# A change to a kernel

A Trainium2 kernel in Tile. Each change is traced through the code before it is run; then its result is given, and at the end why.

## The inputs

From the reference program:

~~~python
kernel_name = 'mk_recurrent_d2_jaxref_r4_040c70'
~~~

The reference program's inputs, by name, type and shape:

~~~text
L0_attn_x: float32 [1, 2048, 512]
L0_attn_Wk: float32 [512, 512]
L0_attn_Wv: float32 [512, 512]
L0_attn_Wr: float32 [512, 512]
L0_attn_Wo: float32 [512, 512]
L0_attn_tm_k: float32 [1, 1, 512]
L0_attn_tm_v: float32 [1, 1, 512]
L0_attn_tm_r: float32 [1, 1, 512]
L0_attn_time_decay: float32 [512]
L0_attn_time_first: float32 [512]
L0_attn_ln_g: float32 [512]
L0_attn_ln_b: float32 [512]
L0_ffn_gate_w: float32 [2, 512]
L0_ffn_w_gate: float32 [2, 2048, 512]
L0_ffn_w_up: float32 [2, 2048, 512]
L0_ffn_w_down: float32 [2, 512, 2048]
L1_attn_Wq_sem: float32 [512, 512]
L1_attn_Wk_sem: float32 [512, 128]
L1_attn_Wq_geo: float32 [512, 512]
L1_attn_Wk_geo: float32 [512, 128]
L1_attn_Wv: float32 [512, 256]
L1_attn_Wo: float32 [1024, 512]
L1_attn_logit_scale: float32 [16]
L1_ffn_shared_w1: float32 [2, 512, 352]
L1_ffn_shared_b1: float32 [2, 352]
L1_ffn_shared_w2: float32 [2, 352, 512]
L1_ffn_shared_b2: float32 [2, 512]
L1_ffn_routed_w1: float32 [16, 512, 352]
L1_ffn_routed_b1: float32 [16, 352]
L1_ffn_routed_w2: float32 [16, 352, 512]
L1_ffn_routed_b2: float32 [16, 512]
L1_ffn_centroids: float32 [16, 512]
L1_ffn_bias: float32 [16]
~~~

## The kernel

This version passes the check below. Parts that the changes do not touch are left out, as marked.

~~~python
from contextlib import ExitStack
import concourse.bass as bass
import concourse.tile as tile
from concourse import mybir
from concourse.masks import make_identity
from concourse._compat import with_exitstack
F32 = mybir.dt.float32
AF = mybir.ActivationFunctionType
ALU = mybir.AluOpType
AX = mybir.AxisListType
PSUM = bass.MemoryType.PSUM
P = 128
T = 2048
D = 512
NT = T // P
NC = D // P
TB = 512
NTB = T // TB
EPS = 1e-5
E0 = 2
FF = 2048
NQ = 4
FQ = FF // NQ
NFQ = FQ // P
RB = 256
NRB = T // RB
VEC = ("tm_k", "tm_v", "tm_r", "decay", "first", "ln_g", "ln_b")
H = 16
HKV = 4
DH = 32
DV = 64
MB = 64
LW = 256
REMOTE = T - LW
NBLK = REMOTE // MB
KP = 32
KA = KP + LW
MASKED = -1.0e9
PADDED = -2.0e9
FULL = (0, 14, 15)
ROPE_BASE = 10000.0
NR = 16
NS = 2
NE = NR + NS
KR = 4
F1 = 352
FCH = (128, 128, 96)
def bc(ap, axis, shape):
    return ap.unsqueeze(axis).to_broadcast(shape)
@with_exitstack
def tile_kernel(ctx: ExitStack, tc: tile.TileContext, a: dict):
    nc = tc.nc
    const = ctx.enter_context(tc.tile_pool(name="const", bufs=1))
    big = ctx.enter_context(tc.tile_pool(name="big", bufs=1))
    small = ctx.enter_context(tc.tile_pool(name="small", bufs=4))
    xres = big.tile([P, NT, D], F32, name="xres")
    acc = big.tile([P, NT, D], F32, name="acc")
    xT = big.tile([P, NC, T + 1], F32, name="xT")
    ident = const.tile([P, P], F32, name="ident")
    make_identity(nc, ident)
    eps = const.tile([P, 1], F32, name="eps")
    nc.vector.memset(eps, EPS)
    vecs = const.tile([P, len(VEC), NC], F32, name="vecs")
    nc.scalar.dma_start(out=vecs, in_=a["vecs"])
    gate0_w = const.tile([P, NC, E0], F32, name="gate0_w")
    nc.scalar.dma_start(out=gate0_w, in_=a["gate0"])
    cent = const.tile([P, NC, NR], F32, name="cent")
    nc.scalar.dma_start(out=cent, in_=a["cent"])
    rbias = const.tile([P, NR], F32, name="rbias")
    nc.scalar.dma_start(out=rbias, in_=a["rbias"].partition_broadcast(P))
    b1 = const.tile([P, NE, len(FCH)], F32, name="b1")
    nc.scalar.dma_start(out=b1, in_=a["b1"])
    wt0 = const.tile([P, NT, E0], F32, name="wt0")
    gall = const.tile([P, NT, 32], F32, name="gall")
    def vec(name, c):
        i = VEC.index(name)
        return vecs[:, i, c : c + 1]
    def norm_stats(src, n):
        mv = small.tile([P, n, 2], F32, tag=f"mv{n}", name="mv")
        for i in range(n):
            st = small.tile([P, 6], F32, tag="bnst", name="st")
            nc.vector.bn_stats(out=st, in_=src[:, i, :])
            nc.vector.bn_aggr(out=mv[:, i, :], in_=st)
        rstd = small.tile([P, n], F32, tag=f"rstd{n}", name="rstd")
        nc.scalar.activation(rstd, mv[:, :, 1], AF.Sqrt, bias=eps)
        nc.vector.reciprocal(out=rstd, in_=rstd)
        return mv, rstd
    def transposed(pool, src, dst):
        tp = pool.tile([P, NC, P], F32, tag="tp", name="tp")
        for c in range(NC):
            nc.tensor.transpose(tp[:, c, :], src[:, c * P : (c + 1) * P], ident)
        nc.scalar.copy(dst, tp)
    nc.vector.memset(xT[:, :, 0:1], 0.0)
    for i in range(0, NT, 4):
        nc.sync.dma_start(
            out=xres[:, i : i + 4, :],
            in_=a["x"][i * P : (i + 4) * P, :].rearrange("(n p) d -> p n d", p=P),
        )
    with tc.tile_pool(name="n0", bufs=3) as n0, tc.tile_pool(
        name="n0ps", bufs=3, space=PSUM
    ) as n0ps, tc.tile_pool(name="n0g", bufs=1, space=PSUM) as n0g:
        lg = n0g.tile([P, NT, E0], F32, name="lg")
        for i in range(0, NT, 4):
            mv, rstd = norm_stats(xres[:, i : i + 4, :], 4)
            for j in range(4):
                xn = n0.tile([P, D], F32, tag="xn", name="xn")
                nc.vector.tensor_scalar(
                    out=xn, in0=xres[:, i + j, :], scalar1=mv[:, j, 0:1],
                    scalar2=rstd[:, j : j + 1], op0=ALU.subtract, op1=ALU.mult,
                )
                t0 = 1 + (i + j) * P
# ... lines 112 to 117 left out
        m = n0.tile([P, NT], F32, tag="m", name="m")
        nc.vector.tensor_reduce(out=m, in_=lg, axis=AX.X, op=ALU.max)
        pr = n0.tile([P, NT, E0], F32, tag="pr", name="pr")
# ... lines 121 to 133 left out
    rwp = rw.enter_context(tc.tile_pool(name="rwkv_w", bufs=1))
    wk = rwp.tile([P, NC, D], F32, name="wk")
    wv = rwp.tile([P, NC, D], F32, name="wv")
    wr = rwp.tile([P, NC, D], F32, name="wr")
    wo = rwp.tile([P, NC, D], F32, name="wo")
    with tc.tile_pool(name="f0w", bufs=2) as f0w, tc.tile_pool(
        name="f0h", bufs=2
    ) as f0h, tc.tile_pool(name="f0s", bufs=3) as f0s, tc.tile_pool(
        name="f0ps", bufs=3, space=PSUM
    ) as f0ps, tc.tile_pool(name="f0y", bufs=2, space=PSUM) as f0y:
        def load0(e, q):
            wg = f0w.tile([P, NC, FQ], F32, tag="wg", name="wg")
            wu = f0w.tile([P, NC, FQ], F32, tag="wu", name="wu")
            wd = f0w.tile([P, NFQ, D], F32, tag="wd", name="wd")
            nc.sync.dma_start(out=wg, in_=a["w_gate"][e, q])
            nc.sync.dma_start(out=wu, in_=a["w_up"][e, q])
            nc.sync.dma_start(out=wd, in_=a["w_down"][e, q])
            return wg, wu, wd
        def hidden0(w, tb):
            wg, wu, _ = w
            cols = slice(1 + tb * TB, 1 + (tb + 1) * TB)
            hT = f0h.tile([P, NFQ, TB], F32, tag="hT", name="hT")
            for f in range(NFQ):
                pg = f0ps.tile([P, TB], F32, tag="pg", name="pg")
                pu = f0ps.tile([P, TB], F32, tag="pu", name="pu")
                for ps, w_ in ((pg, wg), (pu, wu)):
                    for c in range(NC):
                        nc.tensor.matmul(
                            out=ps, lhsT=w_[:, c, f * P : (f + 1) * P],
                            rhs=xT[:, c, cols], start=(c == 0), stop=(c == NC - 1),
                        )
                sg = f0s.tile([P, TB], F32, tag="sg", name="sg")
                nc.scalar.activation(sg, pg, AF.Silu)
                nc.vector.tensor_tensor(out=hT[:, f, :], in0=sg, in1=pu, op=ALU.mult)
            return hT
        def down0(w, e, q, tb, hT):
            for s in range(TB // P):
                t = tb * (TB // P) + s
                py = f0y.tile([P, D], F32, tag="py", name="py")
                for f in range(NFQ):
                    nc.tensor.matmul(
                        out=py, lhsT=hT[:, f, s * P : (s + 1) * P], rhs=w[2][:, f, :],
                        start=(f == 0), stop=(f == NFQ - 1),
                    )
                wt = wt0[:, t, e : e + 1]
                if e == 0 and q == 0:
                    nc.vector.tensor_scalar(
                        out=acc[:, t, :], in0=py, scalar1=wt, scalar2=None, op0=ALU.mult
                    )
                else:
                    nc.vector.scalar_tensor_tensor(
                        out=acc[:, t, :], in0=py, scalar=wt, in1=acc[:, t, :],
                        op0=ALU.mult, op1=ALU.add,
                    )
        pending = None
        for e in range(E0):
            for q in range(NQ):
                w = load0(e, q)
                for tb in range(NTB):
                    hT = hidden0(w, tb)
                    if pending is not None:
                        down0(*pending)
                    pending = (w, e, q, tb, hT)
        down0(*pending)
        for w_, n in ((wk, "Wk"), (wv, "Wv"), (wr, "Wr"), (wo, "Wo")):
            nc.sync.dma_start(out=w_, in_=a[n])
    with tc.tile_pool(name="rc", bufs=1) as rc, tc.tile_pool(
        name="rb", bufs=1
    ) as rb, tc.tile_pool(name="r1", bufs=1) as r1, tc.tile_pool(
        name="rps", bufs=1, space=PSUM
    ) as rps, tc.tile_pool(name="rtp", bufs=1, space=PSUM) as rtp:
        S4 = [P, NC, RB]
        ones = rc.tile([P, P], F32, name="ones")
        nc.vector.memset(ones, 1.0 / D)
        nge = rc.tile([P, NC], F32, name="nge")
        nc.scalar.activation(nge, vecs[:, VEC.index("decay"), :], AF.Exp)
        nc.vector.tensor_scalar(out=nge, in0=nge, scalar1=-1.0, scalar2=None, op0=ALU.mult)
        st_p = rc.tile([P, NC, RB + 1], F32, name="st_p")
        st_a = rc.tile([P, NC, RB + 1], F32, name="st_a")
        st_b = rc.tile([P, NC, RB + 1], F32, name="st_b")
# ... lines 214 to 216 left out
        for b in range(NRB):
            t0 = b * RB
            cur = xT[:, :, 1 + t0 : 1 + t0 + RB]
            prev = xT[:, :, t0 : t0 + RB]
            diff = rb.tile(S4, F32, tag="diff", name="diff")
            nc.gpsimd.tensor_tensor(out=diff, in0=cur, in1=prev, op=ALU.subtract)
            def mixed(tm, w_, tag):
                xm = rb.tile(S4, F32, tag="xm", bufs=2, name="xm")
                for c in range(NC):
                    nc.vector.scalar_tensor_tensor(
                        out=xm[:, c, :], in0=diff[:, c, :], scalar=vec(tm, c),
                        in1=prev[:, c, :], op0=ALU.mult, op1=ALU.add,
                    )
                ps = rps.tile(S4, F32, tag=tag, name=tag)
# ... lines 231 to 238 left out
            k = rb.tile(S4, F32, tag="k", bufs=2, name="k")
            nc.scalar.copy(k, pk)
            ku = r1.tile(S4, F32, tag="ku", name="ku")
# ... lines 242 to 244 left out
            v = rb.tile(S4, F32, tag="v", name="v")
            nc.scalar.copy(v, pv)
            pr = mixed("tm_r", wr, "pkr")
            r = rb.tile(S4, F32, tag="r", name="r")
# ... lines 249 to 259 left out
            ex = r1.tile([P, 4, NC, RB], F32, tag="ex", name="ex")
            e1, e2, f1, f2 = (ex[:, i] for i in range(4))
            qt = r1.tile(S4, F32, tag="qt", name="qt")
# ... lines 263 to 285 left out
            pm = rps.tile([P, RB], F32, tag="pm", name="pm")
# ... lines 287 to 292 left out
            pq = rps.tile([P, RB], F32, tag="pm", name="pq")
# ... lines 294 to 297 left out
            rs = rb.tile([P, RB], F32, tag="rs", name="rs")
# ... lines 299 to 301 left out
            for c in range(NC):
                nc.scalar.activation(
                    num[:, c, :], num[:, c, :], AF.Identity,
                    bias=vec("ln_b", c), scale=vec("ln_g", c),
                )
            y = rb.tile(S4, F32, tag="y", name="y")
            nc.gpsimd.tensor_tensor(out=y, in0=num, in1=r, op=ALU.mult)
            i0 = t0 // P
            n = RB // P
            nc.scalar.activation(acc[:, i0 : i0 + n, :], acc[:, i0 : i0 + n, :], AF.Silu)
            for s in range(n):
                po = rps.tile([P, D], F32, tag="po", name="po")
                for c in range(NC):
                    nc.tensor.matmul(
                        out=po, lhsT=y[:, c, s * P : (s + 1) * P], rhs=wo[:, c, :],
                        start=(c == 0), stop=(c == NC - 1),
                    )
                g = acc[:, i0 + s, :]
                nc.vector.tensor_tensor(out=g, in0=po, in1=g, op=ALU.mult)
                nc.gpsimd.tensor_tensor(
                    out=xres[:, i0 + s, :], in0=xres[:, i0 + s, :], in1=g, op=ALU.add
                )
            mv, rstd = norm_stats(xres[:, i0 : i0 + n, :], n)
            for s in range(n):
                nc.vector.tensor_scalar(
                    out=acc[:, i0 + s, :], in0=xres[:, i0 + s, :], scalar1=mv[:, s, 0:1],
                    scalar2=rstd[:, s : s + 1], op0=ALU.subtract, op1=ALU.mult,
                )
                transposed(rtp, acc[:, i0 + s, :], xT[:, :, t0 + s * P : t0 + (s + 1) * P])
    rw.close()
    aw = ctx.enter_context(tc.tile_pool(name="attn_w", bufs=1))
    wqs = aw.tile([P, NC, H * DH], F32, name="wqs")
    wqg = aw.tile([P, NC, H * DH], F32, name="wqg")
    woa = aw.tile([P, H * DV // P, D], F32, name="woa")
    kw = ExitStack()
    kwp = kw.enter_context(tc.tile_pool(name="attn_kw", bufs=1, side="right"))
    wks = kwp.tile([P, NC, HKV * DH], F32, name="wks")
    wkg = kwp.tile([P, NC, 3 * HKV * DH // 2], F32, name="wkg")
    wva = kwp.tile([P, NC, HKV * DV], F32, name="wva")
    with tc.tile_pool(name="rt", bufs=1) as rt, tc.tile_pool(
        name="rt2", bufs=2
    ) as rt2, tc.tile_pool(name="rtps", bufs=1, space=PSUM) as rtps, tc.tile_pool(
        name="rtps2", bufs=2, space=PSUM
    ) as rtps2:
        b2 = rt.tile([P, D], F32, name="b2")
        nc.sync.dma_start(out=b2, in_=a["b2"])
        gT = rt.tile([P, NT // 4, P], F32, name="gT")
        lower = rt.tile([P, NR, NR], F32, name="lower")
        nc.gpsimd.memset(lower, 1.0)
        nc.gpsimd.affine_select(
            out=lower, in_=lower, compare_op=ALU.is_gt, fill=0.0, base=0,
            pattern=[[1, NR], [-1, NR]], channel_multiplier=0,
        )
        ps = rtps.tile([P, NT, NR], F32, name="ps")
        for i in range(NT):
            for c in range(NC):
                nc.tensor.matmul(
                    out=ps[:, i, :], lhsT=xT[:, c, i * P : (i + 1) * P], rhs=cent[:, c, :],
                    start=(c == 0), stop=(c == NC - 1),
                )
        sc = rt.tile([P, NT, NR], F32, name="sc")
        nc.scalar.activation(sc, ps, AF.Sigmoid)
        nc.vector.tensor_tensor(out=sc, in0=sc, in1=bc(rbias, 1, [P, NT, NR]), op=ALU.add)
        rank = rt.tile([P, NT, NR], F32, name="rank")
        HT = NT // 4
        C4 = [P, HT, NR, NR]
        for j in range(0, NT, HT):
            s = sc[:, j : j + HT, :]
            other, own = bc(s, 2, C4), bc(s, 3, C4)
            cmp = rt2.tile(C4, F32, tag="cmp", name="cmp")
            tie = rt2.tile(C4, F32, tag="tie", name="tie")
            nc.vector.tensor_tensor(out=cmp, in0=other, in1=own, op=ALU.is_gt)
            nc.vector.tensor_tensor(out=tie, in0=other, in1=own, op=ALU.is_equal)
            nc.gpsimd.tensor_tensor(out=tie, in0=tie, in1=bc(lower, 1, C4), op=ALU.mult)
            nc.vector.tensor_tensor(out=cmp, in0=cmp, in1=tie, op=ALU.add)
            nc.vector.tensor_reduce(
                out=rank[:, j : j + HT, :], in_=cmp, axis=AX.X, op=ALU.add
            )
        nc.vector.memset(gall, 0.0)
        nc.vector.memset(gall[:, :, NR : NR + NS], 1.0)
        g = gall[:, :, 0:NR]
        nc.vector.tensor_scalar(out=g, in0=rank, scalar1=float(KR), scalar2=None, op0=ALU.is_lt)
        nc.vector.tensor_tensor(out=g, in0=g, in1=sc, op=ALU.mult)
        tot = rt.tile([P, NT], F32, name="tot")
        nc.vector.tensor_reduce(out=tot, in_=g, axis=AX.X, op=ALU.add)
        nc.vector.tensor_scalar(out=tot, in0=tot, scalar1=1e-8, scalar2=None, op0=ALU.max)
        nc.vector.reciprocal(out=tot, in_=tot)
        nc.vector.tensor_tensor(out=g, in0=g, in1=bc(tot, 2, [P, NT, NR]), op=ALU.mult)
        for j in range(NT // 4):
            tp = rtps2.tile([P, P], F32, tag="tp", name="tp")
            nc.tensor.transpose(
                tp, gall[:, 4 * j : 4 * j + 4, :].rearrange("p n e -> p (n e)"), ident
            )
            nc.scalar.copy(gT[:, j, :], tp)
        for i in range(NT):
            r0 = 32 * (i % 4)
            pb = rtps2.tile([P, D], F32, tag="pb", name="pb")
            nc.tensor.matmul(
                out=pb, lhsT=gT[r0 : r0 + 32, i // 4, :], rhs=b2[r0 : r0 + 32, :],
                start=True, stop=True,
            )
            nc.vector.tensor_tensor(out=acc[:, i, :], in0=pb, in1=acc[:, i, :], op=ALU.add)
    with tc.tile_pool(name="m1w", bufs=3) as m1w, tc.tile_pool(
        name="m1h", bufs=3
    ) as m1h, tc.tile_pool(name="m1ps", bufs=4, space=PSUM) as m1ps, tc.tile_pool(
        name="m1y", bufs=3, space=PSUM
    ) as m1y:
        def load1(e):
            w1 = m1w.tile([P, NC, F1], F32, tag="w1", name="w1")
            w2 = m1w.tile([P, len(FCH), D], F32, tag="w2", name="w2")
            nc.sync.dma_start(out=w1, in_=a["w1"][e])
            nc.sync.dma_start(out=w2, in_=a["w2"][e])
            return w1, w2
        def hidden1(w, e, tb):
            cols = slice(tb * TB, (tb + 1) * TB)
            hT = m1h.tile([P, len(FCH), TB], F32, tag="hT", name="hT")
            for f, n in enumerate(FCH):
                ph = m1ps.tile([P, TB], F32, tag="ph", name="ph")
                for c in range(NC):
                    nc.tensor.matmul(
                        out=ph[0:n, :], lhsT=w[0][:, c, f * P : f * P + n],
                        rhs=xT[:, c, cols], start=(c == 0), stop=(c == NC - 1),
                    )
                nc.scalar.activation(
                    hT[0:n, f, :], ph[0:n, :], AF.Relu, bias=b1[0:n, e, f : f + 1]
                )
            return hT
        def down1(w, e, tb, hT):
            for s in range(TB // P):
                t = tb * (TB // P) + s
                py = m1y.tile([P, D], F32, tag="py", name="py")
                for f, n in enumerate(FCH):
                    nc.tensor.matmul(
                        out=py, lhsT=hT[0:n, f, s * P : (s + 1) * P], rhs=w[1][0:n, f, :],
                        start=(f == 0), stop=(f == len(FCH) - 1),
                    )
                nc.vector.scalar_tensor_tensor(
                    out=acc[:, t, :], in0=py, scalar=gall[:, t, e : e + 1],
                    in1=acc[:, t, :], op0=ALU.mult, op1=ALU.add,
                )
        pending = None
        for e in range(NE):
            w = load1(e)
            for tb in range(NTB):
                hT = hidden1(w, e, tb)
                if pending is not None:
                    down1(*pending)
                pending = (w, e, tb, hT)
        down1(*pending)
# ... lines 451 to 453 left out
        ):
            nc.sync.dma_start(out=w_, in_=a[n])
    ak = ctx.enter_context(tc.tile_pool(name="attn_k", bufs=1))
    k_sem = ak.tile([P, HKV, KA], F32, name="k_sem")
    k_geo = ak.tile([P, 2, 2, KA], F32, name="k_geo")
    kd_sem = ak.tile([P, H, KP], F32, name="kd_sem")
    kd_geo = ak.tile([P, 2, H, KP], F32, name="kd_geo")
    v_pool = ak.tile([P, HKV, 4 * DV], F32, name="v_pool")
    v_loc = ak.tile([P, LW // P, HKV * DV], F32, name="v_loc")
    sm_sem = ak.tile([P, HKV, 4], F32, name="sm_sem")
    sm_geo = ak.tile([P, 2, 8], F32, name="sm_geo")
    m_pool = ak.tile([P, NT, KP], F32, name="m_pool")
    n_pool = ak.tile([P, NT, KP], F32, name="n_pool")
    with tc.tile_pool(name="kp", bufs=1) as kp, tc.tile_pool(
        name="kp2", bufs=2
    ) as kp2, tc.tile_pool(name="kps", bufs=2, space=PSUM) as kps:
        rep = kp.tile([P, 2, 2, P], F32, name="rep")
        nc.scalar.dma_start(out=rep, in_=a["rep"])
        rows = kp.tile([P, 12], F32, name="rows")
        nc.scalar.dma_start(out=rows, in_=a["rows"])
        ls = kp.tile([P, H], F32, name="ls")
        nc.scalar.dma_start(out=ls, in_=a["logit_scale"].partition_broadcast(P))
        nc.scalar.activation(ls, ls, AF.Exp)
        nc.vector.tensor_scalar(
            out=ls, in0=ls, scalar1=DH ** -0.5, scalar2=None, op0=ALU.mult
        )
        nc.vector.tensor_tensor(
            out=sm_sem, in0=ls.rearrange("p (g h) -> p g h", h=4),
            in1=bc(rows[:, 0:4], 1, [P, HKV, 4]), op=ALU.mult,
        )
        nc.vector.tensor_tensor(
            out=sm_geo, in0=ls.rearrange("p (g h) -> p g h", h=8),
            in1=bc(rows[:, 4:12], 1, [P, 2, 8]), op=ALU.mult,
        )
        nc.gpsimd.memset(m_pool, 1.0)
        nc.gpsimd.memset(n_pool, 0.0)
        for t_, fill in ((m_pool, 0.0), (n_pool, MASKED)):
            nc.gpsimd.affine_select(
                out=t_, in_=t_, compare_op=ALU.is_ge, fill=fill, base=1 - MB,
                pattern=[[P, NT], [-MB, KP]], channel_multiplier=1,
# ... lines 494 to 496 left out
        xp = kp.tile([P, NC, 4, KP], F32, name="xp")
# ... lines 498 to 509 left out
        pv = kps.tile([P, HKV * DV], F32, tag="ps", name="pv")
# ... lines 511 to 522 left out
        for j in range(LW // P):
            pl = kps.tile([P, HKV * DV], F32, tag="ps", name="pl")
# ... lines 525 to 531 left out
        wrep = kp.tile([P, NC, HKV, 4, DH], F32, name="wrep")
# ... lines 533 to 536 left out
        for g in range(HKV):
            pk = kps.tile([P, KA], F32, tag="ps", name="pk")
# ... lines 539 to 551 left out
        kg = kp.tile([P, KA], F32, name="kg")
        nc.vector.memset(kg[:, NBLK:KP], 0.0)
        HP = P // 2
        for tb in range(NTB):
            cols = slice(tb * TB, (tb + 1) * TB)
            cs = kp2.tile([P, TB], F32, tag="cs", name="cs")
            sn = kp2.tile([P, TB], F32, tag="sn", name="sn")
            nc.sync.dma_start(out=cs, in_=a["cos"][:, cols])
            nc.sync.dma_start(out=sn, in_=a["sin"][:, cols])
            for w0, tab in ((0, cs), (HP, sn)):
                pg = kps.tile([P, TB], F32, tag="ps", name="pg")
# ... lines 563 to 568 left out
            kr = kp2.tile([P, TB], F32, tag="kr", name="kr")
# ... lines 570 to 582 left out
        for p in range(2):
            for hf in range(2):
                pk = kps.tile([P, KA], F32, tag="ps", name="pk")
# ... lines 586 to 593 left out
    QB = 256
    with tc.tile_pool(name="aq", bufs=1) as aq, tc.tile_pool(
        name="aq2", bufs=2
    ) as aq2, tc.tile_pool(name="as", bufs=2) as as_, tc.tile_pool(
        name="af", bufs=1
    ) as af, tc.tile_pool(name="ps_q", bufs=2, space=PSUM) as ps_q, tc.tile_pool(
        name="ps_s", bufs=2, space=PSUM
    ) as ps_s, tc.tile_pool(name="ps_t", bufs=1, space=PSUM) as ps_t, tc.tile_pool(
        name="ps_o", bufs=1, space=PSUM
    ) as ps_o:
        m_loc = af.tile([P, KA], F32, name="m_loc")
        n_loc = af.tile([P, KA], F32, name="n_loc")
        def softmax(s, heads, keys, neg):
            sh = [P, heads, keys]
            nc.vector.tensor_tensor(out=s, in0=s, in1=bc(neg, 1, sh), op=ALU.add)
            mx = small.tile([P, heads], F32, tag=f"mx{heads}", name="mx")
            nc.vector.tensor_reduce(out=mx, in_=s, axis=AX.X, op=ALU.max)
            nc.vector.tensor_tensor(out=s, in0=s, in1=bc(mx, 2, sh), op=ALU.subtract)
            nc.scalar.activation(s, s, AF.Exp)
            nc.vector.tensor_reduce(out=mx, in_=s, axis=AX.X, op=ALU.add)
            nc.vector.reciprocal(out=mx, in_=mx)
            nc.vector.tensor_tensor(out=s, in0=s, in1=bc(mx, 2, sh), op=ALU.mult)
        def pooled_tile(i, qs, qg, u, oT):
            cols = slice(u * P, (u + 1) * P)
            ps = ps_s.tile([P, H, KP], F32, tag="ps", name="ps")
# ... lines 619 to 629 left out
            s = as_.tile([P, H, KP], F32, tag="s", name="s")
# ... lines 631 to 634 left out
            pt = ps_t.tile([P, HKV, P], F32, tag="pt", name="pt")
# ... lines 636 to 639 left out
            sT = as_.tile([P, HKV, P], F32, tag="sT", name="sT")
            nc.scalar.copy(sT, pt)
            po = ps_o.tile([P, 2 * HKV, P], F32, tag="po", name="po")
# ... lines 643 to 649 left out
        def full_tile(i, qs, qg, u, oT):
# ... lines 651 to 660 left out
            po = ps_o.tile([P, 2 * HKV, P], F32, tag="po", name="po")
            for g in range(HKV):
                qh = af.tile([P, 3, 4, P], F32, tag="qh", name="qh")
# ... lines 664 to 673 left out
                s = af.tile([P, 4, KA], F32, tag="s", name="s")
                for h in range(4):
                    ps = ps_s.tile([P, KA], F32, tag="ps", name="ps")
# ... lines 677 to 684 left out
                sp = af.tile([P, 4, KP], F32, tag="sp", name="sp")
                nc.gpsimd.tensor_copy(sp, s[:, :, 0:KP])
                pt = ps_t.tile([P, HKV, P], F32, tag="pt", name="pt")
                nc.tensor.transpose(pt[:, 0, :], sp.rearrange("p h k -> p (h k)"), ident)
                sT = as_.tile([P, P], F32, tag="spT", name="spT")
                nc.scalar.copy(sT, pt[:, 0, :])
                for h in range(4):
                    pl = ps_t.tile([P, LW // P, P], F32, tag="pt", name="pl")
# ... lines 693 to 695 left out
                    lT = as_.tile([P, LW // P, P], F32, tag="lT", name="lT")
# ... lines 697 to 709 left out
        for b in range(T // QB):
            tc0 = slice(b * QB, (b + 1) * QB)
            cs = aq2.tile([P, QB], F32, tag="cs", name="cs")
            sn = aq2.tile([P, QB], F32, tag="sn", name="sn")
# ... lines 714 to 717 left out
            qs = aq.tile([P, HKV, QB], F32, tag="qs", name="qs")
            for g in range(HKV):
                pq = ps_q.tile([P, QB], F32, tag="pq", name="pq")
# ... lines 721 to 726 left out
            qg = aq.tile([P, 2, 2, QB], F32, tag="qg", name="qg")
            for p in range(2):
                ab = []
                for hf in range(2):
                    pq = ps_q.tile([P, QB], F32, tag="pq", name="pq")
# ... lines 732 to 738 left out
                t1 = aq.tile([P, QB], F32, tag="t1", name="t1")
                t2 = aq.tile([P, QB], F32, tag="t2", name="t2")
# ... lines 741 to 750 left out
            for u in range(n):
                i = b * n + u
                oT = as_.tile([P, 2 * HKV, P], F32, tag="oT", name="oT")
                (full_tile if i in FULL else pooled_tile)(i, qs, qg, u, oT)
                pw = ps_q.tile([P, D], F32, tag="pw", bufs=1, name="pw")
# ... lines 756 to 764 left out
def _arrays(inp):
    import numpy as np
    def get(n):
        return np.asarray(inp[n])
    def kxn(w):
        k, n = w.shape
        return w.reshape(k // P, P, n).transpose(1, 0, 2)
    def cols(v):
        return v.reshape(NC, P).T
    def padded(v, n, axis):
        w = [(0, 0)] * v.ndim
        w[axis] = (0, n - v.shape[axis])
        return np.pad(v, w)
    o = {"x": get("L0_attn_x").reshape(T, D)}
    names = ("tm_k", "tm_v", "tm_r", "time_decay", "time_first", "ln_g", "ln_b")
    o["vecs"] = np.stack([cols(get("L0_attn_" + n).reshape(D)) for n in names], axis=1)
    for n in ("Wk", "Wv", "Wr", "Wo"):
        o[n] = kxn(get("L0_attn_" + n).T)
    o["gate0"] = kxn(get("L0_ffn_gate_w").T)
    for n in ("w_gate", "w_up"):
        w = get("L0_ffn_" + n).reshape(E0, NQ, FQ, NC, P)
        o[n] = w.transpose(0, 1, 4, 3, 2)
    w = get("L0_ffn_w_down").reshape(E0, D, NQ, NFQ, P)
    o["w_down"] = w.transpose(0, 2, 4, 3, 1)
    o["Wq_sem"] = kxn(get("L1_attn_Wq_sem"))
    w = get("L1_attn_Wq_geo").reshape(D, 2, 8, 2, DH // 2)
    o["Wq_geo"] = kxn(w.transpose(0, 1, 3, 2, 4).reshape(D, H * DH))
    o["Wk_sem"] = kxn(get("L1_attn_Wk_sem"))
    w = get("L1_attn_Wk_geo").reshape(D, HKV, 2, DH // 2).transpose(0, 2, 1, 3)
    w = w.reshape(D, HKV * DH)
    o["Wk_geo"] = kxn(np.concatenate([w, w[:, : HKV * DH // 2]], axis=1))
    o["Wv1"] = kxn(get("L1_attn_Wv"))
    o["Wo1"] = kxn(get("L1_attn_Wo"))
    o["logit_scale"] = get("L1_attn_logit_scale")
    def both(n):
        return np.concatenate([get("L1_ffn_routed_" + n), get("L1_ffn_shared_" + n)], axis=0)
    fp = P * len(FCH)
    o["w1"] = both("w1").reshape(NE, NC, P, F1).transpose(0, 2, 1, 3)
    o["w2"] = padded(both("w2"), fp, 1).reshape(NE, len(FCH), P, D).transpose(0, 2, 1, 3)
    o["b1"] = padded(both("b1"), fp, 1).reshape(NE, len(FCH), P).transpose(2, 0, 1)
    o["b2"] = np.tile(padded(both("b2"), 32, 0), (4, 1))
    o["cent"] = kxn(get("L1_ffn_centroids").T)
    o["rbias"] = get("L1_ffn_bias")
    half = DH // 2
    inv = (1.0 / ROPE_BASE ** (np.arange(0, DH, 2, dtype=np.float32) / DH)).astype(np.float32)
    ang = np.arange(T, dtype=np.float32)[None, :] * inv[:, None]
    o["cos"] = np.tile(np.cos(ang), (P // half, 1)).astype(np.float32)
    o["sin"] = np.tile(np.sin(ang), (P // half, 1)).astype(np.float32)
    r = np.arange(P)
    rep = np.zeros((P, 2, 2, P), np.float32)
    for p in range(2):
        for hf in range(2):
            rep[hf * 64 + (2 * p + r // 64) * half + r % half, p, hf, r] = 1.0
    o["rep"] = rep
    o["rows"] = np.concatenate(
        [r[:, None] // DH == np.arange(4), r[:, None] // half == np.arange(8)], axis=1
    ).astype(np.float32)
    return {n: np.ascontiguousarray(v) for n, v in o.items()}
def kernel(**inputs):
    import concourse.bacc as _bacc
    from concourse.bass_utils import run_bass_kernel_spmd as _run
    nc = _bacc.Bacc("TRN2", target_bir_lowering=False, num_devices=1)
    arrays, aps = {}, {}
    for name, v in _arrays(inputs).items():
        arrays[f"in_{name}_dram"] = v
        aps[name] = nc.dram_tensor(
            f"in_{name}_dram", v.shape, mybir.dt.from_np(v.dtype), kind="ExternalInput"
        ).ap()
    aps["out"] = nc.dram_tensor("out_0_dram", (T, D), F32, kind="ExternalOutput").ap()
    with tile.TileContext(nc) as tc:
        tile_kernel(tc, aps)
    res = _run(nc, [arrays], core_ids=[0])
    return res.results[0]["out_0_dram"].reshape(1, T, D)
~~~

## The check

Each version is built for the chip and then run in the instruction-level simulator with its race detector on. The run must end, and the outputs must be finite and agree with the reference within bounds. A version can fail by a data race, a semaphore race, a deadlock, NaN or inf, wrong values, a read of memory that it has not written, or a refusal by the build. The simulator fills memory that was never written with NaN and refuses most reads of bytes that still belong to an earlier tile. Tile gives a tile its slot at its first write; tiles of one tag take their slots in the order in which the code first writes them, while other ready work may be reordered; a deadlock over slots is found when the kernel is built.

## Change 1, to the kernel above

~~~diff
--- before.py
+++ after.py
@@ -5,6 +5,7 @@
 from concourse.masks import make_identity
 from concourse._compat import with_exitstack
 F32 = mybir.dt.float32
+I32 = mybir.dt.int32
 AF = mybir.ActivationFunctionType
 ALU = mybir.AluOpType
 AX = mybir.AxisListType
@@ -45,6 +46,11 @@
 KR = 4
 F1 = 352
 FCH = (128, 128, 96)
+NF1 = len(FCH)
+W1C = NC * F1
+W2C = NF1 * D
+WPC = W1C + W2C + NF1
+NRT = T * KR // P + NR
 def bc(ap, axis, shape):
     return ap.unsqueeze(axis).to_broadcast(shape)
 @with_exitstack
@@ -68,10 +74,17 @@
     nc.scalar.dma_start(out=cent, in_=a["cent"])
     rbias = const.tile([P, NR], F32, name="rbias")
     nc.scalar.dma_start(out=rbias, in_=a["rbias"].partition_broadcast(P))
-    b1 = const.tile([P, NE, len(FCH)], F32, name="b1")
-    nc.scalar.dma_start(out=b1, in_=a["b1"])
+    upper = const.tile([P, P], F32, name="upper")
+    nc.scalar.dma_start(out=upper, in_=a["upper"])
+    slot = const.tile([P, NT, KR], I32, name="slot")
+    gk = const.tile([P, NT, KR], F32, name="gk")
+    tile_e = const.tile([1, NRT], I32, name="tile_e")
     wt0 = const.tile([P, NT, E0], F32, name="wt0")
-    gall = const.tile([P, NT, 32], F32, name="gall")
+    dram = ctx.enter_context(tc.tile_pool(name="rows", bufs=1, space=bass.MemoryType.DRAM))
+    xs = dram.tile([NRT * P, D], F32, name="xs")
+    ys = dram.tile([NRT * P, D], F32, name="ys")
+    zero = const.tile([P, D], F32, name="zero")
+    nc.gpsimd.memset(zero, 0.0)
     def vec(name, c):
         i = VEC.index(name)
         return vecs[:, i, c : c + 1]
@@ -185,10 +198,16 @@
                         out=acc[:, t, :], in0=py, scalar=wt, in1=acc[:, t, :],
                         op0=ALU.mult, op1=ALU.add,
                     )
+        fill = NRT // (E0 * NQ)
         pending = None
         for e in range(E0):
             for q in range(NQ):
                 w = load0(e, q)
+                r0 = (e * NQ + q) * fill * P
+                nc.sync.dma_start(
+                    out=xs[r0 : r0 + fill * P, :].rearrange("(n p) d -> p n d", p=P),
+                    in_=bc(zero, 1, [P, fill, D]),
+                )
                 for tb in range(NTB):
                     hT = hidden0(w, tb)
                     if pending is not None:
@@ -340,18 +359,23 @@
     wva = kwp.tile([P, NC, HKV * DV], F32, name="wva")
     with tc.tile_pool(name="rt", bufs=1) as rt, tc.tile_pool(
         name="rt2", bufs=2
-    ) as rt2, tc.tile_pool(name="rtps", bufs=1, space=PSUM) as rtps, tc.tile_pool(
-        name="rtps2", bufs=2, space=PSUM
-    ) as rtps2:
-        b2 = rt.tile([P, D], F32, name="b2")
-        nc.sync.dma_start(out=b2, in_=a["b2"])
-        gT = rt.tile([P, NT // 4, P], F32, name="gT")
+    ) as rt2, tc.tile_pool(name="rtps", bufs=1, space=PSUM) as rtps:
         lower = rt.tile([P, NR, NR], F32, name="lower")
         nc.gpsimd.memset(lower, 1.0)
         nc.gpsimd.affine_select(
             out=lower, in_=lower, compare_op=ALU.is_gt, fill=0.0, base=0,
             pattern=[[1, NR], [-1, NR]], channel_multiplier=0,
         )
+        sums = rt.tile([P, P], F32, name="sums")
+        nc.vector.memset(sums, 1.0)
+        first = rt.tile([P, NR, NT], F32, name="first")
+        nc.vector.memset(first, 1.0)
+        nc.vector.memset(first[:, :, 0:1], 0.0)
+        steps = rt.tile([P, NT], F32, name="steps")
+        nc.scalar.dma_start(out=steps, in_=a["tile_no"][0:NT].partition_broadcast(P))
+        nc.vector.tensor_scalar(out=steps, in0=steps, scalar1=float(P), scalar2=None, op0=ALU.mult)
+        tno = rt.tile([1, NRT], F32, name="tno")
+        nc.scalar.dma_start(out=tno, in_=a["tile_no"].unsqueeze(0))
         ps = rtps.tile([P, NT, NR], F32, name="ps")
         for i in range(NT):
             for c in range(NC):
@@ -377,82 +401,207 @@
             nc.vector.tensor_reduce(
                 out=rank[:, j : j + HT, :], in_=cmp, axis=AX.X, op=ALU.add
             )
-        nc.vector.memset(gall, 0.0)
-        nc.vector.memset(gall[:, :, NR : NR + NS], 1.0)
-        g = gall[:, :, 0:NR]
-        nc.vector.tensor_scalar(out=g, in0=rank, scalar1=float(KR), scalar2=None, op0=ALU.is_lt)
-        nc.vector.tensor_tensor(out=g, in0=g, in1=sc, op=ALU.mult)
+        sel = rt.tile([P, NT, NR], F32, name="sel")
+        nc.vector.tensor_scalar(
+            out=sel, in0=rank, scalar1=float(KR), scalar2=None, op0=ALU.is_lt
+        )
+        within = rtps.tile([P, NT, NR], F32, name="within")
+        nc.tensor.matmul(
+            out=within.rearrange("p n e -> p (n e)"), lhsT=upper,
+            rhs=sel.rearrange("p n e -> p (n e)"), start=True, stop=True,
+        )
+        count = rtps.tile([P, NT, NR], F32, name="count")
+        nc.tensor.matmul(
+            out=count.rearrange("p n e -> p (n e)"), lhsT=sums,
+            rhs=sel.rearrange("p n e -> p (n e)"), start=True, stop=True,
+        )
+        cnt = rt.tile([P, NR, NT], F32, name="cnt")
+        nc.scalar.copy(cnt, count.rearrange("p n e -> p e n"))
+        run = rt.tile([P, NR, NT], F32, name="run")
+        nc.vector.tensor_tensor_scan(
+            out=run.rearrange("p e n -> p (e n)"), data0=first.rearrange("p e n -> p (e n)"),
+            data1=cnt.rearrange("p e n -> p (e n)"), initial=0.0, op0=ALU.mult, op1=ALU.add,
+        )
+        full = rt.tile([P, NR, NT], F32, name="full")
+        nc.vector.tensor_tensor(
+            out=full, in0=run[:, :, NT - 1 : NT].to_broadcast([P, NR, NT]),
+            in1=bc(steps, 1, [P, NR, NT]), op=ALU.is_gt,
+        )
+        ntl = rt.tile([P, NR], F32, name="ntl")
+        nc.vector.tensor_reduce(out=ntl, in_=full, axis=AX.X, op=ALU.add)
+        end = rt.tile([P, NR], F32, name="end")
+        nc.vector.tensor_tensor_scan(
+            out=end, data0=sums[:, 0:NR], data1=ntl, initial=0.0, op0=ALU.mult, op1=ALU.add
+        )
+        past = rt.tile([1, NRT, NR], F32, name="past")
+        nc.vector.tensor_tensor(
+            out=past, in0=bc(tno, 2, [1, NRT, NR]), in1=bc(end[0:1], 1, [1, NRT, NR]),
+            op=ALU.is_ge,
+        )
+        te = rt.tile([1, NRT], F32, name="te")
+        nc.vector.tensor_reduce(out=te, in_=past, axis=AX.X, op=ALU.add)
+        nc.vector.tensor_scalar(
+            out=tile_e, in0=te, scalar1=float(NR - 1), scalar2=None, op0=ALU.min
+        )
+        nc.vector.tensor_tensor(out=end, in0=end, in1=ntl, op=ALU.subtract)
+        nc.vector.tensor_tensor(out=run, in0=run, in1=cnt, op=ALU.subtract)
+        nc.vector.scalar_tensor_tensor(
+            out=run, in0=bc(end, 2, [P, NR, NT]), scalar=float(P), in1=run,
+            op0=ALU.mult, op1=ALU.add,
+        )
+        row = rt.tile([P, NT, NR], F32, name="row")
+        nc.vector.tensor_tensor(
+            out=row, in0=within, in1=run.rearrange("p e n -> p n e"), op=ALU.add
+        )
+        slf = rt.tile([P, NT, KR], F32, name="slf")
+        for k in range(KR):
+            for src, dst in ((row, slf), (sc, gk)):
+                one = rt2.tile([P, NT, NR], F32, tag="one", name="one")
+                nc.vector.scalar_tensor_tensor(
+                    out=one, in0=rank, scalar=float(k), in1=src,
+                    op0=ALU.is_equal, op1=ALU.mult,
+                )
+                nc.vector.tensor_reduce(out=dst[:, :, k], in_=one, axis=AX.X, op=ALU.add)
+        nc.vector.tensor_copy(slot, slf)
         tot = rt.tile([P, NT], F32, name="tot")
-        nc.vector.tensor_reduce(out=tot, in_=g, axis=AX.X, op=ALU.add)
+        nc.vector.tensor_reduce(out=tot, in_=gk, axis=AX.X, op=ALU.add)
         nc.vector.tensor_scalar(out=tot, in0=tot, scalar1=1e-8, scalar2=None, op0=ALU.max)
         nc.vector.reciprocal(out=tot, in_=tot)
-        nc.vector.tensor_tensor(out=g, in0=g, in1=bc(tot, 2, [P, NT, NR]), op=ALU.mult)
-        for j in range(NT // 4):
-            tp = rtps2.tile([P, P], F32, tag="tp", name="tp")
-            nc.tensor.transpose(
-                tp, gall[:, 4 * j : 4 * j + 4, :].rearrange("p n e -> p (n e)"), ident
-            )
-            nc.scalar.copy(gT[:, j, :], tp)
-        for i in range(NT):
-            r0 = 32 * (i % 4)
-            pb = rtps2.tile([P, D], F32, tag="pb", name="pb")
-            nc.tensor.matmul(
-                out=pb, lhsT=gT[r0 : r0 + 32, i // 4, :], rhs=b2[r0 : r0 + 32, :],
-                start=True, stop=True,
-            )
-            nc.vector.tensor_tensor(out=acc[:, i, :], in0=pb, in1=acc[:, i, :], op=ALU.add)
+        nc.vector.tensor_tensor(out=gk, in0=gk, in1=bc(tot, 2, [P, NT, KR]), op=ALU.mult)
+    for i in range(NT):
+        for k in range(KR):
+            ins = nc.gpsimd.indirect_dma_start(
+                out=xs, out_offset=bass.IndirectOffsetOnAxis(ap=slot[:, i, k : k + 1], axis=0),
+                in_=acc[:, i, :], in_offset=None,
+            )
+            tc.add_to_no_dep_group("rows_out", ins.ins)
     with tc.tile_pool(name="m1w", bufs=3) as m1w, tc.tile_pool(
-        name="m1h", bufs=3
-    ) as m1h, tc.tile_pool(name="m1ps", bufs=4, space=PSUM) as m1ps, tc.tile_pool(
+        name="m1t", bufs=2, space=PSUM
+    ) as m1t, tc.tile_pool(name="m1ps", bufs=3, space=PSUM) as m1ps, tc.tile_pool(
         name="m1y", bufs=3, space=PSUM
     ) as m1y:
+        UP, DOWN, BIAS = 0, W1C, W1C + W2C
         def load1(e):
-            w1 = m1w.tile([P, NC, F1], F32, tag="w1", name="w1")
-            w2 = m1w.tile([P, len(FCH), D], F32, tag="w2", name="w2")
-            nc.sync.dma_start(out=w1, in_=a["w1"][e])
-            nc.sync.dma_start(out=w2, in_=a["w2"][e])
-            return w1, w2
-        def hidden1(w, e, tb):
+            w = m1w.tile([P, WPC], F32, tag="w", name="w")
+            nc.sync.dma_start(out=w, in_=a["experts"][e])
+            return w
+        def up(w, f, n, c):
+            o = UP + c * F1 + f * P
+            return w[:, o : o + n]
+        def down(w, f, n):
+            return w[0:n, DOWN + f * D : DOWN + (f + 1) * D]
+        def relu(dst, src, w, f, n):
+            nc.scalar.activation(
+                dst, src, AF.Relu, bias=w[0:n, BIAS + f : BIAS + f + 1]
+            )
+        rows_of = tuple(n + (f == NF1 - 1) for f, n in enumerate(FCH))
+        last = FCH[-1]
+        sh = ExitStack()
+        m1h = sh.enter_context(tc.tile_pool(name="m1h", bufs=2))
+        ws = [load1(NR + s) for s in range(NS)]
+        def hidden_shared(tb):
             cols = slice(tb * TB, (tb + 1) * TB)
-            hT = m1h.tile([P, len(FCH), TB], F32, tag="hT", name="hT")
-            for f, n in enumerate(FCH):
-                ph = m1ps.tile([P, TB], F32, tag="ph", name="ph")
-                for c in range(NC):
-                    nc.tensor.matmul(
-                        out=ph[0:n, :], lhsT=w[0][:, c, f * P : f * P + n],
-                        rhs=xT[:, c, cols], start=(c == 0), stop=(c == NC - 1),
-                    )
-                nc.scalar.activation(
-                    hT[0:n, f, :], ph[0:n, :], AF.Relu, bias=b1[0:n, e, f : f + 1]
-                )
+            hT = m1h.tile([P, NS, NF1, TB], F32, tag="hT", name="hT")
+            nc.gpsimd.memset(hT[last : last + 1, :, NF1 - 1, :], 1.0)
+            for e, w in enumerate(ws):
+                for f, n in enumerate(FCH):
+                    ph = m1ps.tile([P, TB], F32, tag="ph", name="ph")
+                    for c in range(NC):
+                        nc.tensor.matmul(
+                            out=ph[0:n, :], lhsT=up(w, f, n, c), rhs=xT[:, c, cols],
+                            start=(c == 0), stop=(c == NC - 1),
+                        )
+                    relu(hT[0:n, e, f, :], ph[0:n, :], w, f, n)
             return hT
-        def down1(w, e, tb, hT):
+        def down_shared(tb, hT):
             for s in range(TB // P):
                 t = tb * (TB // P) + s
                 py = m1y.tile([P, D], F32, tag="py", name="py")
-                for f, n in enumerate(FCH):
-                    nc.tensor.matmul(
-                        out=py, lhsT=hT[0:n, f, s * P : (s + 1) * P], rhs=w[1][0:n, f, :],
-                        start=(f == 0), stop=(f == len(FCH) - 1),
-                    )
-                nc.vector.scalar_tensor_tensor(
-                    out=acc[:, t, :], in0=py, scalar=gall[:, t, e : e + 1],
-                    in1=acc[:, t, :], op0=ALU.mult, op1=ALU.add,
+                for e, w in enumerate(ws):
+                    for f, n in enumerate(rows_of):
+                        nc.tensor.matmul(
+                            out=py, lhsT=hT[0:n, e, f, s * P : (s + 1) * P],
+                            rhs=down(w, f, n), start=(e == 0 and f == 0),
+                            stop=(e == NS - 1 and f == NF1 - 1),
+                        )
+                nc.vector.tensor_tensor(
+                    out=acc[:, t, :], in0=py, in1=acc[:, t, :], op=ALU.add
                 )
         pending = None
-        for e in range(NE):
-            w = load1(e)
-            for tb in range(NTB):
-                hT = hidden1(w, e, tb)
-                if pending is not None:
-                    down1(*pending)
-                pending = (w, e, tb, hT)
-        down1(*pending)
+        for tb in range(NTB):
+            hT = hidden_shared(tb)
+            if pending is not None:
+                down_shared(*pending)
+            pending = (tb, hT)
+        down_shared(*pending)
+        sh.close()
+        rt_ = ExitStack()
+        m1f = rt_.enter_context(tc.tile_pool(name="m1f", bufs=1))
+        m1x = rt_.enter_context(tc.tile_pool(name="m1x", bufs=3))
+        hts = [m1f.tile([P, NF1, P], F32, name=f"ht{i}") for i in range(3)]
+        for h in hts:
+            nc.gpsimd.memset(h[last : last + 1, NF1 - 1, :], 1.0)
+        def hidden_rows(j):
+            e = nc.values_load(
+                tile_e[0:1, j : j + 1], engines=[mybir.EngineType.SP], min_val=0, max_val=NR - 1,
+                skip_runtime_bounds_check_because="it is a count of at most NR, cut at NR - 1",
+            )
+            w = m1w.tile([P, WPC], F32, tag="w", name="w")
+            nc.sync.dma_start(
+                out=w, in_=a["experts"][bass.ds(e, 1)].rearrange("e p n -> p (e n)")
+            )
+            x = m1x.tile([P, D], F32, tag="x", name="x")
+            nc.sync.dma_start(out=x, in_=xs[j * P : (j + 1) * P, :])
+            tp = m1t.tile([P, NC, P], F32, tag="tp", name="tp")
+            for c in range(NC):
+                nc.tensor.transpose(tp[:, c, :], x[:, c * P : (c + 1) * P], ident)
+            xg = m1x.tile([P, NC, P], F32, tag="xg", name="xg")
+            nc.scalar.copy(xg, tp)
+            ph = m1ps.tile([P, NF1, P], F32, tag="ph", name="ph")
+            hT = hts[j % len(hts)]
+            for f, n in enumerate(FCH):
+                for c in range(NC):
+                    nc.tensor.matmul(
+                        out=ph[0:n, f, :], lhsT=up(w, f, n, c), rhs=xg[:, c, :],
+                        start=(c == 0), stop=(c == NC - 1),
+                    )
+                relu(hT[0:n, f, :], ph[0:n, f, :], w, f, n)
+            return w, hT
+        def down_rows(j, w, hT):
+            py = m1y.tile([P, D], F32, tag="py", name="py")
+            for f, n in enumerate(rows_of):
+                nc.tensor.matmul(
+                    out=py, lhsT=hT[0:n, f, :], rhs=down(w, f, n),
+                    start=(f == 0), stop=(f == NF1 - 1),
+                )
+            y = m1x.tile([P, D], F32, tag="y", name="y")
+            nc.vector.tensor_copy(y, py)
+            nc.scalar.dma_start(out=ys[j * P : (j + 1) * P, :], in_=y)
+        pending = None
+        for j in range(NRT):
+            w, hT = hidden_rows(j)
+            if pending is not None:
+                down_rows(*pending)
+            pending = (j, w, hT)
+        down_rows(*pending)
+        rt_.close()
         for w_, n in (
             (wks, "Wk_sem"), (wkg, "Wk_geo"), (wva, "Wv1"),
             (wqs, "Wq_sem"), (wqg, "Wq_geo"), (woa, "Wo1"),
         ):
             nc.sync.dma_start(out=w_, in_=a[n])
+    with tc.tile_pool(name="yb", bufs=4) as yb:
+        for i in range(NT):
+            for k in range(KR):
+                y = yb.tile([P, D], F32, tag="y", name="y")
+                nc.gpsimd.indirect_dma_start(
+                    out=y, out_offset=None, in_=ys,
+                    in_offset=bass.IndirectOffsetOnAxis(ap=slot[:, i, k : k + 1], axis=0),
+                )
+                nc.vector.scalar_tensor_tensor(
+                    out=acc[:, i, :], in0=y, scalar=gk[:, i, k : k + 1], in1=acc[:, i, :],
+                    op0=ALU.mult, op1=ALU.add,
+                )
     ak = ctx.enter_context(tc.tile_pool(name="attn_k", bufs=1))
     k_sem = ak.tile([P, HKV, KA], F32, name="k_sem")
     k_geo = ak.tile([P, 2, 2, KA], F32, name="k_geo")
@@ -798,11 +947,14 @@
     o["logit_scale"] = get("L1_attn_logit_scale")
     def both(n):
         return np.concatenate([get("L1_ffn_routed_" + n), get("L1_ffn_shared_" + n)], axis=0)
-    fp = P * len(FCH)
-    o["w1"] = both("w1").reshape(NE, NC, P, F1).transpose(0, 2, 1, 3)
-    o["w2"] = padded(both("w2"), fp, 1).reshape(NE, len(FCH), P, D).transpose(0, 2, 1, 3)
-    o["b1"] = padded(both("b1"), fp, 1).reshape(NE, len(FCH), P).transpose(2, 0, 1)
-    o["b2"] = np.tile(padded(both("b2"), 32, 0), (4, 1))
+    fp = P * NF1
+    w1 = both("w1").reshape(NE, NC, P, F1).transpose(0, 2, 1, 3).reshape(NE, P, W1C)
+    w2 = np.concatenate([both("w2"), both("b2")[:, None, :]], axis=1)
+    w2 = padded(w2, fp, 1).reshape(NE, NF1, P, D).transpose(0, 2, 1, 3).reshape(NE, P, W2C)
+    b1 = padded(both("b1"), fp, 1).reshape(NE, NF1, P).transpose(0, 2, 1)
+    o["experts"] = np.concatenate([w1, w2, b1], axis=2)
+    o["upper"] = np.triu(np.ones((P, P), np.float32), 1)
+    o["tile_no"] = np.arange(NRT, dtype=np.float32)
     o["cent"] = kxn(get("L1_ffn_centroids").T)
     o["rbias"] = get("L1_ffn_bias")
     half = DH // 2
~~~

### Trace

**1. Hunks.**
- Constants: `W1C`=1408, `W2C`=1536, `WPC`=2947, `NRT`=2048·4/128+16=80.
- `const` drops `b1`, `gall` and gains `upper`, `slot`, `gk`, `tile_e`, `zero`. DRAM tiles `xs`, `ys` are [10240, 512].
- The layer-0 loop gains zero-fill DMAs into `xs`.
- Router setup drops `rtps2`, `b2`, `gT` and gains `sums`, `first`, `steps`, `tno`.
- Router and experts: PSUM `within`, `count`, two scans, `slot`, `gk`; 64 scatters in group `rows_out`; PSUM pools `m1t`/`m1ps`/`m1y`; a shared pass, 80 routed tiles, 64 gathers.
- Host: `experts`, `upper`, `tile_no`.

**2. Is all of `xs` written before it is read?** `fill`=80//8=10. `r0` runs 0, 1280, …, 8960, and the last fill ends at 10240, the row count. The source `bc(zero, 1, …)` repeats with step 0, and the Trainium skill's "DMA: Bandwidth & Descriptors" allows a repeating source. Each destination row is named once. `nc.gpsimd.memset(zero, 0.0)` writes `zero` before the first fill.

**3. SBUF, in bytes per partition.** The limit is about 208 KiB = 212992, and tiles are rounded to 32 B.
- Always live: `big` 32768+32768+32800=98336; `const` 512+32+128+32+256+64+512+256+256+320+128+2048=4544; `small` 4·256=1024. Base 103904.
- Layer-0 FFN: 32768+49152+16384+6144=104448, total 208352.
- Recurrent phase, printed tiles: 32768+12928+33792+24576=104064, total 207968.
- Shared experts: `aw` 32768, `kwp` 9216, `m1w` 3·11808=35424, `m1h` 24576, total 205888. The routed pass swaps 24576 for 4608+18432 and is smaller.
- Attention: 32768+25728+10240+4096+19456+13568=105856, total 209760, leaving 3232. Adding `kwp` gives 218976, which exceeds the limit, and the original, with about 1 KiB less `const`, would exceed it too. Since the original builds, `kwp` is closed by then; that line is left out.
- Router: about 16 KiB plus 18432 over 145888, far below the limit.

**4. PSUM banks.** `ps`, `within`, `count` are 1024 B each and take 3 banks. The expert phase takes `tp` 2·2048 B, `ph` 3·max(2048, 1536) and `py` 3, which is 8 banks. The total equals the limit.

**5. Are the slots right and distinct?**
- `upper[p,m]`=1 for p<m, so `within[m]` counts earlier selected tokens of the same tile. `count` holds the tile total on every partition.
- The scan state·`first`+`cnt` resets at n=0 for each expert, so `run[:, e, 15]` is the expert's total.
- `steps`=0, 128, …, 1920, so `ntl`=⌈total/128⌉. Total 512 gives 4, 513 gives 5, 0 gives 0, 2048 gives 16.
- The totals sum to 8192, so Σ`ntl` < 64+16=80.
- With totals 513 and 500, `end`=5, 9. Tile 4 counts no `end`≤4 and gets expert 0; tile 5 gets expert 1. Tile 79 counts 16, is cut to 15, and computes on zero rows with finite results.
- `past` reads `end` before `end -= ntl` in the code, on one tracked tile. Then `row`=128·start+earlier tiles+`within`. Expert 1's rows run 640…1139, inside its tiles 5–8.
- The tie term makes ranks a permutation, so `rank == k` picks one expert. All 8192 slots are distinct whole numbers below 10240, exact in fp32 and in I32.

**6. Gates.** `gk[:, :, k]` is `sc` at rank k, divided by max(sum, 1e-8). These are the four nonzero entries of the old `g`. All four k-columns of `gk` and `slf` are written before `tot` and `tensor_copy(slot, slf)` read them.

**7. Operand legality.** `row` has one PSUM input, `within`. `count` is read by ScalarE. GpSimd touches only SBUF and DRAM, and it issues the indirect DMAs. The two-input VectorE instructions start both inputs at partition 0, `past` included. The memsets of `hT` and `hts` start at partition 96, a quadrant start. `slot` and `tile_e` are 4-byte outputs in SBUF.

**8. Does the removed `pb` term survive?** `b2` is appended as `w2` row 352=2·128+96, which is chunk 2, partition 96. `rows_of`=(128, 128, 97). `hT[96:97, …, 2, :]` is set to 1.0 on each shared `hT` and once on each of `hts`, and `relu` writes only 0:96 of that chunk, so the ones stay. Routed output includes `b2[e]` and is scaled by `gk`; shared output has weight 1, as `gall[:, :, 16:18]` had. The waits removed with `gT` and `pb` guarded only removed tiles and the old update of `acc`. `up` offsets c·352+f·128 end at 1408, `down` ends at 2944, and the bias sits at 2944–2946.

**9. Three groups in one bank of `ph`.** Groups f=0, 1, 2 write columns 0, 128, 256 of one bank, each with `start`. The Trainium skill's "PSUM — Partial Sum Buffer" says a start clears the bits and not the data, and that matmuls complete in program order. Group 0's four matmuls come before group 1's start, so no open group is disturbed. `relu` of f=0 against the matmuls of f=1 is a same-bank pair of two engines within one tile, which Tile serializes.

**10. The scatters, the riskiest new access.** `add_to_no_dep_group("rows_out", …)` names only the 64 scatters.
- Could two write the same row? Step 5 shows all slots are distinct, within one DMA and across DMAs.
- Scatter against the fill: the fills are outside the group and write the tracked tile `xs`.
- Scatter reading `acc[:, i, :]` against `out=acc[:, t, :]` in `down_shared`: the VectorE write is outside the group and follows in the code, so the rows sent are the normalized ones.
- `in_=xs[j*P:(j+1)*P]` must wait for all 64 scatters, each of which names the whole of `xs` as output. How the group is recorded for later readers is internal to the builder, and the Trainium skill does not say.

**11. Slots and queues.** Tag `w` has 3 slots. `ws` hold two until the last `down_shared`, and j=0 takes the third. j=1 needs a `ws` slot, freed by work written earlier. At j=40, `w` 39 and 40 are live and 41 can load once 38 is released by `down_rows(38)`, written during trip 39. `hts[j%3]` is rewritten at j+3, after `down_rows(j)` in trip j+1. The `ys` store on ScalarE's queue needs `py` of j−1, whose `relu`s precede it in the code. No cycle forms.

**12. Gather.** The trailing `down_rows(*pending)` writes tile 79, so all of `ys` is written before the gathers. Each `y` is consumed at once, with 4 slots. The attention phase reads `acc` after the last update, through tracked accesses in lines left out.

**13. Registers.** There are 80 `values_load` calls on SP, each used by one DMA directly after it. The value lies in 0…15, inside `experts`' 18 entries. Whether the loads are hoisted far enough to exhaust registers depends on the scheduler, which the printed lines do not decide.

**14. Weighing.** No printed line leads to a certain fault: indices, gates, biases, space and banks all close. The open possibilities are a build refusal (registers, the 3232 B margin, a new instruction form), then a race on `xs`. The riskiest access is the unordered scatter, closed by `row = within + run`, which makes the slots distinct, and by the zero fill. The version is expected to pass, with moderate confidence.

Verdict before the run: it passes the check (chance of passing: 55 in 100).

### Result

The version passed the check.

## Why change 1 passed

A near version produced NaN or inf:

~~~text
NonfiniteError: xs_4335 has 11264 nan elements, 17.1875%
~~~

From that version to this one:

~~~diff
--- before.py
+++ after.py
@@ -81,4 +81,9 @@
     tile_e = const.tile([1, NRT], I32, name="tile_e")
     wt0 = const.tile([P, NT, E0], F32, name="wt0")
+    dram = ctx.enter_context(tc.tile_pool(name="rows", bufs=1, space=bass.MemoryType.DRAM))
+    xs = dram.tile([NRT * P, D], F32, name="xs")
+    ys = dram.tile([NRT * P, D], F32, name="ys")
+    zero = const.tile([P, D], F32, name="zero")
+    nc.gpsimd.memset(zero, 0.0)
     def vec(name, c):
         i = VEC.index(name)
@@ -194,8 +199,14 @@
                         op0=ALU.mult, op1=ALU.add,
                     )
+        fill = NRT // (E0 * NQ)
         pending = None
         for e in range(E0):
             for q in range(NQ):
                 w = load0(e, q)
+                r0 = (e * NQ + q) * fill * P
+                nc.sync.dma_start(
+                    out=xs[r0 : r0 + fill * P, :].rearrange("(n p) d -> p n d", p=P),
+                    in_=bc(zero, 1, [P, fill, D]),
+                )
                 for tb in range(NTB):
                     hT = hidden0(w, tb)
@@ -347,7 +358,4 @@
     wkg = kwp.tile([P, NC, 3 * HKV * DH // 2], F32, name="wkg")
     wva = kwp.tile([P, NC, HKV * DV], F32, name="wva")
-    dram = ctx.enter_context(tc.tile_pool(name="rows", bufs=1, space=bass.MemoryType.DRAM))
-    xs = dram.tile([NRT * P, D], F32, name="xs")
-    ys = dram.tile([NRT * P, D], F32, name="ys")
     with tc.tile_pool(name="rt", bufs=1) as rt, tc.tile_pool(
         name="rt2", bufs=2
~~~

The weakest place is the whole-tile load `nc.sync.dma_start(out=x, in_=xs[j * P : (j + 1) * P, :])`. The scatters write 2048·4 = 8192 of the 10240 rows of `xs`. The other 2048 rows are never written by them: the tail of each expert's last tile and the unused tiles up to `NRT`. The deciding rule comes from the check: memory never written holds NaN.

The fill loop keeps the load right. `fill = NRT // (E0 * NQ)` is 10, so eight DMAs of 1280 rows from `zero` cover all 10240 rows. They stay outside the group `rows_out`, and the race detector raised nothing between them, the scatters and the loads.

The near version declared `xs` without `zero` and without the fill. Its message reports 11264 NaN elements at 17.1875%, so the view holds 65536 = 128·512 elements, one `x` load. 11264/512 = 22 unwritten rows beside 106 real ones, likely the last tile of an expert; the message names no `j`.

By the code, padding rows map to rows of `ys` that no `slot` names, so on a chip stale values there would likely not reach the output (not run).

The trace in hindsight. The forecast was right. Steps 2 and 5 decided it: the fill ends at row 10240, and the 8192 slots are distinct.

Step 3's sums hold for the tiles they count: `small` has five printed tags of 32 B, plus 32 B and 64 B for the `mx` of 4 and 16 heads that the shapes of `s` imply, so 4·256=1024. They count no tile of the left-out lines, so "leaving 3232" is an upper bound on the margin.

Step 3's closing of `kwp` and step 12's attention reads rested on left-out lines; steps 10 and 13 rested on builder behaviour. The pass settles space, SP registers and the `rows_out` ordering for the build and simulator only.

To carry over. When an indirect scatter fills only some rows of a padded DRAM buffer and later loads read whole tiles, count scattered rows against allocated rows and find the write that covers the remainder before the first load.
